# A change to a kernel

A Trainium2 kernel in raw Bass. Each change is traced through the code before it is run; then its result is given, and at the end why.

## The inputs

From the reference program:

~~~python
kernel_name = 'mk_adaln_ffn_d1_seqx_r8_2e0ff6'
~~~

The reference program's inputs, by name, type and shape:

~~~text
x: float32 [128, 32, 512]
itok_B_3_7: int32 [128]
L0_cond_A: float32 [8, 512, 16]
L0_cond_B: float32 [8, 16, 512]
L0_ffn_gate_w: int32 [1376, 512]
L0_ffn_gate_s: float32 [1376, 1]
L0_ffn_up_w: int32 [1376, 512]
L0_ffn_up_s: float32 [1376, 1]
L0_ffn_down_w: int32 [512, 1376]
L0_ffn_down_s: float32 [512, 1]
~~~

## The kernel

This version passes the check below. Lines that stand in the diff are not repeated here, as marked.

~~~python
from contextlib import ExitStack
import numpy as np
import concourse.bass as bass
from concourse import mybir
F32 = mybir.dt.float32
F32R = mybir.dt.float32r
BF16 = mybir.dt.bfloat16
I32 = mybir.dt.int32
ALU = mybir.AluOpType
ACT = mybir.ActivationFunctionType
AX = mybir.AxisListType
P = 128
NB, TOK, D = 128, 32, 512
NA, R = 8, 16
F = 1376
HALVES, SLOTS = 2, 4
TERMS = 4
PER = P // TOK
NG = NB // PER
DC = D // P
CW = 512
CHUNKS = [(c, min(CW, F - c)) for c in range(0, F, CW)]
NC = len(CHUNKS)
AGW = 2 * F
# ... lines 25 to 33 stand in the diff
    k = np.zeros((P, NCONST * P), np.float32)
    def put(n, m):
        k[:, n * P:(n + 1) * P] = m
    put(IDENT, np.eye(P))
    src = np.arange(P)
    half, slot, rank = src // (SLOTS * R), src // R % SLOTS, src % R
    dst = np.arange(P)
    dhalf, term, drank = dst // (TERMS * R), dst // R % TERMS, dst % R
    same = (half[:, None] == dhalf) & (rank[:, None] == drank)
    put(WHI, same & (term % 2 == 0))
    put(WLO, same & (term % 2 == 1))
    for s in range(SLOTS):
        put(SELHI + s, same & (slot[:, None] == s) & (term // 2 == 0))
        put(SELLO + s, same & (slot[:, None] == s) & (term // 2 == 1))
# ... lines 48 to 55 stand in the diff
        engine.wait_ge(sem, count)
def over_groups(engine, group):
    for k in range(UNROLL):
        group(0, k)
    with engine.Fori(1, NG // UNROLL - 1) as turn:
        for k in range(UNROLL):
            group(turn * UNROLL, k)
    for k in range(UNROLL):
        group(NG - UNROLL, k)
def program(nc, x, ids, lora_a, lora_b, gate_w, gate_s, up_w, up_s, down_w, down_s, consts, out):
    with ExitStack() as ctx:
        def sb(name, shape, dt):
            return ctx.enter_context(nc.sbuf_tensor(name, shape, dt))
        def sem(name):
            return ctx.enter_context(nc.semaphore(name))
        kb = sb("consts_bf", [P, NCONST * P], BF16)
# ... lines 72 to 78 stand in the diff
        adapter_of_row = kf[:, ADAPTER * P:ADAPTER * P + 1]
        def selector(n):
            return kr[:, (n - WHI) * P:(n - WHI + 1) * P]
        ids_col = sb("ids_col", [P, 1], I32)
        ids_row = sb("ids_row", [P, NB], I32)
        slot_col = sb("slot_col", [P, 1], I32)
        slot_row = sb("slot_row", [P, NB], I32)
        key_col = sb("key_col", [P, 1], F32)
        key_row = sb("key_row", [P, NB], F32)
        before = sb("before", [P, NB], F32)
        place = sb("place", [P, 1], F32)
        ids_f = sb("ids_f", [P, 1], F32)
        permute = sb("permute", [P, NB], F32)
        ids_wide = sb("ids_wide", [P, P], F32)
# ... lines 93 to 99 stand in the diff
        a_lo = sb("a_lo", [P, DC, P], F32R)
        b_nat = sb("b_nat", [P, D], F32)
        bt = sb("bt", [P, DC, P], F32)
        scales = sb("scales", [P, AGW], F32)
        down_scale = sb("down_scale", [P, D], F32)
# ... lines 105 to 113 stand in the diff
        xt = sb("xt", [P, D], F32)
        um = sb("um", [P, P], F32)
# ... lines 116 to 122 stand in the diff
        h_lo = sb("h_lo", [P, 2, CW], F32R)
        y = sb("y", [P, 2, D], F32)
        bank = [ctx.enter_context(nc.psum_tensor(f"bank{n}", [P, CW], F32)) for n in range(8)]
# ... lines 126 to 134 stand in the diff
        NW = 2 * NC + DC
        w_in = [sem(f"w_in{n}") for n in range(NW)]
        sort_step, consts_ready = sem("sort_step"), sem("consts_ready")
        permute_ready, sorted_ready, order_ready = sem("permute_ready"), sem("sorted_ready"), sem("order_ready")
        bt_ready, bt_copied = sem("bt_ready"), sem("bt_copied")
        a_split = sem("a_split")
        wt_ready, wt_copied = sem("wt_ready"), [sem("wt_copied_dve"), sem("wt_copied_act")]
        ag_ready, ag_scaled, ag_hi_ready, ag_lo_ready = sem("ag_ready"), sem("ag_scaled"), sem("ag_hi_ready"), sem("ag_lo_ready")
        sel_ready, sel_copied = sem("sel_ready"), [sem("sel_copied_dve"), sem("sel_copied_act")]
        x_loaded = [sem(f"x_loaded{k}") for k in range(UNROLL)]
# ... lines 145 to 151 stand in the diff
        y_stored = [sem("y_stored0"), sem("y_stored1")]
        def w_block(n):
            if n < 2 * NC:
                return D, blocks_of(CHUNKS[n // 2][1])
            return F, [(0, P)]
        def w_parts(n):
            width, tiles = w_block(n)
            full = sum(size == P for _, size in tiles)
            parts = [(P, 0, full * width)]
            if full < len(tiles):
                parts.append((tiles[-1][1], full * width, width))
            return parts
        def wt_copies():
            for n in range(NW):
                for q in range(DC if n < 2 * NC else NC):
# ... lines 167 to 174 stand in the diff
            sp.dma_start(ids_row[:, :], ids.rearrange("(o b) -> o b", o=1).to_broadcast([P, NB])).then_inc(ids_in, 16)
            sp.dma_start(ids_col[:, :], ids.rearrange("(b o) -> b o", o=1)).then_inc(ids_in, 16)
            sp.dma_start(kb[:, 0:WHI * P], consts[:, 0:WHI * P]).then_inc(sort_consts_in, 16)
            for c in range(DC):
                sp.dma_start(a_f[:, c, :].rearrange("p (i r) -> p i r", i=NA),
                             lora_a[:, c * P:(c + 1) * P, :].rearrange("i p r -> p i r")).then_inc(a_in, 16)
            sp.dma_start(b_nat[:, :], lora_b.rearrange("i r d -> (i r) d")).then_inc(b_in, 16)
            sp.dma_start(scales[:, 0:F], gate_s.rearrange("f o -> o f").to_broadcast([P, F])).then_inc(scales_in, 16)
            sp.dma_start(scales[:, F:AGW], up_s.rearrange("f o -> o f").to_broadcast([P, F])).then_inc(scales_in, 16)
            sp.dma_start(down_scale[:, :], down_s.rearrange("d o -> o d").to_broadcast([P, D])).then_inc(scales_in, 16)
            sp.dma_start(kb[:, WHI * P:NCONST * P], consts[:, WHI * P:NCONST * P]).then_inc(consts_in, 16)
            rows_in = x.rearrange("b n d -> (b n) d")
            rows_out = out.rearrange("b n d -> (b n) d")
            def batches_of(g):
                return [sp.value_load(order[0:1, bass.ds(g * PER + j, 1)], min_val=0, max_val=NB - 1) for j in range(PER)]
            def load_x(base, k, ahead):
                slot = (k + ahead) % UNROLL
                batches = batches_of(base + (k + ahead))
                if not (isinstance(base, int) and base + k + ahead < UNROLL):
                    sp.wait_ge(res_ready, base + (k + ahead + 1 - UNROLL))
                for j, b in enumerate(batches):
                    sp.dma_start(x_in[j * TOK:(j + 1) * TOK, slot, :], rows_in[bass.ds(b * TOK, TOK), :]).then_inc(x_loaded[slot], 16)
            def store_y(base, k, back):
                g = base + (k - back)
                half = (k - back) % 2
                batches = batches_of(g)
                sp.wait_ge(res_ready, g + 1)
                for j, b in enumerate(batches):
                    sp.dma_start(rows_out[bass.ds(b * TOK, TOK), :], y[j * TOK:(j + 1) * TOK, half, :]).then_inc(y_stored[half], 16)
            sp.wait_ge(order_ready, 1)
            load_x(0, 0, 0)
            load_x(0, 0, 1)
            def group(base, k):
                last = isinstance(base, int) and base + k + 2 >= NG
                if not last:
                    load_x(base, k, 2)
                if not (isinstance(base, int) and base + k == 0):
                    store_y(base, k, 1)
            over_groups(sp, group)
            store_y(NG - UNROLL, UNROLL - 1, 0)
            for half in range(2):
                sp.wait_ge(y_stored[half], 16 * PER * NG // 2)
        @block.gpsimd
        def _(pool):
            for n in range(NW):
                if n >= NBF:
                    pool.wait_ge(wt_ready, WT_FIRST[n - NBF + 1])
                if n < 2 * NC:
                    src = gate_w if n % 2 == 0 else up_w
                    f0 = CHUNKS[n // 2][0]
                    for rows, c0, cols in w_parts(n):
                        r0, tiles = f0 + c0 // D * P, cols // D
                        pool.dma_start(w_bf[0:rows, n % NBF, c0:c0 + cols].rearrange("p (t d) -> p t d", t=tiles),
                                       src[r0:r0 + rows * tiles, :].rearrange("(t p) d -> p t d", t=tiles)).then_inc(w_in[n], 16)
# ... lines 229 to 248 stand in the diff
            add_residual(NG - UNROLL, UNROLL - 1, 0)
# ... lines 250 to 256 stand in the diff
                    engine.wait_ge(ag_ready, n - 1)
                copy(gt[:, n % 2, q, 0:width], src[:, 0:width]).then_inc(wt_copied[engine_no], 1)
            else:
                c = n - 2 * NC
                tiles = blocks_of(CHUNKS[q][1])
                full = sum(size == P for _, size in tiles)
                k0 = CHUNKS[q][0] // P
                last = copy(down_t[:, k0:k0 + full, c * P:(c + 1) * P],
                            src[:, 0:full * P].rearrange("p (t d) -> p t d", t=full))
                if full < len(tiles):
                    size = tiles[-1][1]
                    last = copy(down_t[0:size, k0 + full, c * P:(c + 1) * P], src[0:size, full * P:(full + 1) * P])
                last.then_inc(wt_copied[engine_no], 1)
        def sel_copy(engine_no, engine, copy, m):
            n, s = divmod(m, SLOTS)
            f0, width = CHUNKS[n // 2]
# ... lines 273 to 289 stand in the diff
                return nc.scalar.activation(dst, src, ACT.Copy)
# ... lines 291 to 301 stand in the diff
                copy(xt[:, :], xt_ps[:, :]).then_inc(xt_copied, 1)
# ... lines 303 to 309 stand in the diff
            def split_hi(s, par):
                act.wait_ge(ht_ready, s + 1)
                reached(act, down_done, s - 1)
                copy(h_hi[:, par, :], ht_ps[:, :]).then_inc(hi_ready, 1)
            def group(base, k):
                g = base + k
                final = isinstance(base, int) and g + 1 == NG
                for c in range(NC):
                    s, par = g * NC + c, (NC * k + c) % 2
                    if c == 0 and not final:
                        copy_xt(g + 1)
                    if c == 2 and not final:
                        copy_w(g + 1, (k + 1) % 2)
                    width = CHUNKS[c][1]
                    act.wait_ge(gu_ready, s + 1)
                    reached(act, h_ready, s - 1)
                    nc.scalar.activation(silu[:, par, 0:width], gate_ps[par][:, 0:width], ACT.Silu).then_inc(silu_ready, 1)
                    if not (isinstance(s, int) and s == 0):
                        split_hi(s - 1, 1 - par)
            over_groups(act, group)
            split_hi(NG * NC - 1, (NG * NC - 1) % 2)
        @block.vector
        def _(dve):
            steps = [0]
            def then(instruction):
                steps[0] += 1
                instruction.then_inc(sort_step, 1)
                dve.wait_ge(sort_step, steps[0])
            dve.wait_ge(ids_in, 32)
            then(nc.vector.tensor_scalar(slot_row[:, :], ids_row[:, :], SLOTS - 1, None, ALU.bitwise_and))
            then(nc.vector.tensor_scalar(slot_col[:, :], ids_col[:, :], SLOTS - 1, None, ALU.bitwise_and))
            dve.wait_ge(sort_consts_in, 16)
            then(nc.vector.tensor_copy(kf[:, :], kb[:, 0:WHI * P]))
            then(nc.vector.scalar_tensor_tensor(key_row[:, :], slot_row[:, :], float(NB), iota, ALU.mult, ALU.add))
            then(nc.vector.scalar_tensor_tensor(key_col[:, :], slot_col[:, :], float(NB), batch_no[:, 0:1], ALU.mult, ALU.add))
            then(nc.vector.tensor_copy(ids_f[:, :], ids_col[:, :]))
            then(nc.vector.tensor_scalar(before[:, :], key_row[:, :], key_col[:, 0:1], None, ALU.is_lt))
# ... lines 347 to 378 stand in the diff
                src = u_ps.rearrange("p (j t) -> p j t", j=PER)
                dve.wait_ge(u_ready, g + 1)
                reached(dve, u_split, g)
                nc.vector.tensor_tensor(um[:, :].rearrange("p (j t) -> p j t", j=PER), src, mask, ALU.mult).then_inc(um_ready, 1)
                reached(dve, w_ready, g)
                dve.wait_ge(um_ready, g + 1)
                nc.vector.tensor_copy(u_hi[:, :], um[:, :]).then_inc(u_hi_ready, 1)
                dve.wait_ge(u_hi_ready, g + 1)
                nc.vector.tensor_tensor(u_lo[:, :], um[:, :], u_hi[:, :], ALU.subtract).then_inc(u_split, 1)
            split_u(0, 0, 0)
            def split_lo(s, par):
                dve.wait_ge(hi_ready, s + 1)
                nc.vector.tensor_tensor(h_lo[:, par, :], ht_ps[:, :], h_hi[:, par, :], ALU.subtract).then_inc(lo_ready, 1)
            def scale_y(base, k, back):
                g, half = base + (k - back), (k - back) % 2
                dve.wait_ge(down_done, NC * (g + 1))
                if not isinstance(g, int) or g >= 2:
                    dve.wait_ge(y_stored[half], 8 * PER * (base + (k - back - half)))
                nc.vector.tensor_tensor(y[:, half, :], y_ps[:, :], down_scale[:, :], ALU.mult).then_inc(y_scaled, 1)
            def group(base, k):
                g = base + k
                final = isinstance(base, int) and g + 1 == NG
                for c in range(NC):
                    s, par = g * NC + c, (NC * k + c) % 2
                    if c == 1 and not final:
                        split_u(base, k, 1)
                    if c == 2 and not (isinstance(g, int) and g == 0):
                        scale_y(base, k, 1)
                    width = CHUNKS[c][1]
                    dve.wait_ge(silu_ready, s + 1)
                    reached(dve, ht_ready, s - 1)
                    nc.vector.tensor_tensor(h[:, par, 0:width], silu[:, par, 0:width], up_ps[par][:, 0:width],
                                            ALU.mult).then_inc(h_ready, 1)
                    if not (isinstance(s, int) and s == 0):
                        split_lo(s - 1, 1 - par)
            over_groups(dve, group)
            split_lo(NG * NC - 1, (NG * NC - 1) % 2)
            scale_y(NG - UNROLL, UNROLL - 1, 0)
        @block.tensor
        def _(pe):
            pe.wait_ge(permute_ready, 1)
            nc.tensor.matmul(uw_ps[:, 0:NB], batch_no, permute[:, :], start=True, stop=True)
            nc.tensor.matmul(uw_ps[:, NB:2 * NB], ids_wide[:, :], permute[:, :], start=True, stop=True).then_inc(sorted_ready, 1)
            pe.wait_ge(b_in, 16)
# ... lines 423 to 436 stand in the diff
                            last = nc.tensor.transpose(dst[:, o:o + size], w_bf[0:size, n % NBF, at:at + P],
                                                       ident_bf[0:size, 0:size])
                    else:
                        for t, (o, size) in enumerate(blocks_of(CHUNKS[q][1])):
                            at = CHUNKS[q][0] + o
                            last = nc.tensor.transpose(dst[0:size, t * P:(t + 1) * P], w_bf[:, n % NBF, at:at + size],
                                                       ident_bf)
                    last.then_inc(wt_ready, 1)
            def ag_products(n):
# ... lines 446 to 479 stand in the diff
                reached(pe, xt_copied, g)
                for c in range(DC):
                    last = nc.tensor.transpose(xt_ps[:, c * P:(c + 1) * P], x_in[:, slot, c * P:(c + 1) * P], ident)
                last.then_inc(xt_ready, 1)
            def down_ranks(g):
                pe.wait_ge(xt_copied, g + 1)
                reached(pe, u_split, g)
                for c in range(DC):
                    last = nc.tensor.matmul(u_ps, bt[:, c, :], xt[:, c * P:(c + 1) * P], start=(c == 0), stop=(c == DC - 1))
                last.then_inc(u_ready, 1)
            def spread_u(g):
                pe.wait_ge(u_split, g + 1)
# ... lines 492 to 528 stand in the diff
                for o, size in blocks_of(CHUNKS[c][1]):
                    last = nc.tensor.transpose(ht_ps[0:size, o:o + P], h[:, par, o:o + size], ident)
                last.then_inc(ht_ready, 1)
            def down(g, s, par, c):
                pe.wait_ge(lo_ready, s + 1)
                if c == 0:
                    reached(pe, y_scaled, g)
                tiles = blocks_of(CHUNKS[c][1])
                for o, size in tiles:
                    n = (CHUNKS[c][0] + o) // P
                    for part in (h_lo, h_hi):
                        last = nc.tensor.matmul(y_ps[:, :], part[0:size, par, o:o + P], down_t[0:size, n, :],
                                                start=(n == 0 and part is h_lo),
                                                stop=(c == NC - 1 and o == tiles[-1][0] and part is h_hi))
                last.then_inc(down_done, 1)
            def group(base, k):
# ... lines 545 to 552 stand in the diff
                        if c == 0:
                            transpose_x(base, k, 1)
                        elif c == 1:
# ... lines 556 to 562 stand in the diff
                        down(g if c == 2 else g - 1, s - 2, par, (c - 2) % NC)
            over_groups(pe, group)
            S = NG * NC
            transpose_h(S - 1, (S - 1) % 2, NC - 1)
            down(NG - 1, S - 2, S % 2, NC - 2)
            down(NG - 1, S - 1, (S - 1) % 2, NC - 1)
def kernel(x, itok_B_3_7, L0_cond_A, L0_cond_B, L0_ffn_gate_w, L0_ffn_gate_s, L0_ffn_up_w, L0_ffn_up_s,
           L0_ffn_down_w, L0_ffn_down_s):
    import concourse.bacc as bacc
    from concourse.bass_utils import run_bass_kernel_spmd
    arrays = {"x_in_dram": x, "ids_dram": itok_B_3_7, "lora_a_dram": L0_cond_A, "lora_b_dram": L0_cond_B,
              "gate_w_dram": L0_ffn_gate_w, "gate_s_dram": L0_ffn_gate_s, "up_w_dram": L0_ffn_up_w,
              "up_s_dram": L0_ffn_up_s, "down_w_dram": L0_ffn_down_w, "down_s_dram": L0_ffn_down_s,
              "consts_dram": constants()}
    arrays = {name: np.ascontiguousarray(a) for name, a in arrays.items()}
    nc = bacc.Bacc("TRN2", target_bir_lowering=False, num_devices=1)
    aps = [nc.dram_tensor(name, a.shape, mybir.dt.from_np(a.dtype), kind="ExternalInput").ap() for name, a in arrays.items()]
    out = nc.dram_tensor("out_dram", (NB, TOK, D), F32, kind="ExternalOutput").ap()
    program(nc, *aps, out)
    r = run_bass_kernel_spmd(nc, [arrays], core_ids=[0])
    return r.results[0]["out_dram"]
~~~

## The check

Each version is built for the chip and then run in the instruction-level simulator with its race detector on. The run must end, and the outputs must be finite and agree with the reference within bounds. A version can fail by a data race, a semaphore race, a deadlock, NaN or inf, wrong values, a read of memory that it has not written, or a refusal by the build. The simulator fills memory that was never written with NaN and refuses most reads of bytes that still belong to an earlier tile. The race detector takes semaphore waits and drains, with what follows from them, as order. Queue order serves between TensorE's matmuls and transposes, except in the row-tile case below; on another engine it does not order a compute instruction's write after an earlier compute instruction's read, whatever the distance. It also counts as data races, when nothing orders them, two engines on one PSUM bank and 32-partition quadrant, reads included; two matmuls from different row tiles of one tiling mode into one bank and quadrant; and two Pool instructions in which different Q7 cores both read or both write the same 16 partitions, the cores being counted from each operand's start partition. A wait on an engine's compute instruction covers its earlier compute instructions. Most reads of SBUF or PSUM bytes last written under another tensor's name are refused, padding included.

## Change 1, to the kernel above

~~~diff
--- before.py
+++ after.py
@@ -25,9 +25,8 @@
 UNROLL = 4
 IOTA, BNUM, IDENT, ADAPTER, WHI, WLO, SELHI = 0, 1, 2, 3, 4, 5, 6
 SELLO = SELHI + SLOTS
-BLOCKS = SELLO + SLOTS
-NSEL = BLOCKS - WHI
-NCONST = BLOCKS + PER
+NCONST = SELLO + SLOTS
+NSEL = NCONST - WHI
 def blocks_of(width):
     return [(o, min(P, width - o)) for o in range(0, width, P)]
 def constants():
@@ -48,8 +47,6 @@
     put(IOTA, np.arange(P)[None, :])
     put(BNUM, np.arange(P)[:, None])
     put(ADAPTER, (src // R)[:, None])
-    for j in range(PER):
-        put(BLOCKS + j, dst[None, :] // TOK == j)
     return k.astype(mybir.dt.np(BF16))
 def reached(engine, sem, count):
     if not isinstance(count, int) or count > 0:
@@ -72,7 +69,6 @@
         kf = sb("consts_f32", [P, WHI * P], F32)
         kr = sb("selectors", [P, NSEL * P], F32R)
         ident_bf = kb[:, IDENT * P:(IDENT + 1) * P]
-        batch_blocks = kb[:, BLOCKS * P:NCONST * P]
         iota = kf[:, IOTA * P:(IOTA + 1) * P]
         batch_no = kf[:, BNUM * P:(BNUM + 1) * P]
         ident = kf[:, IDENT * P:(IDENT + 1) * P]
@@ -93,7 +89,9 @@
         order = sb("order", [1, NB], I32)
         sorted_ids = sb("sorted_ids", [1, NB], I32)
         sorted_slots = sb("sorted_slots", [1, NB], I32)
-        meets = sb("meets", [1, NG], I32)
+        routes = sb("routes", [1, NG, 2], I32)
+        slots_wide = sb("slots_wide", [P, NB], I32)
+        slot_mask = sb("slot_mask", [P, SLOTS, NB], F32)
         adapter_mask = sb("adapter_mask", [P, NB], F32)
         a_f = sb("a_f", [P, DC, P], F32)
         a_hi = sb("a_hi", [P, DC, P], F32R)
@@ -105,9 +103,9 @@
         NBF = 4
         w_bf = sb("w_bf", [P, NBF, 4 * D], BF16)
         gt = sb("gt", [P, 2, DC, CW], F32R)
-        ag = sb("ag", [P, CW], F32)
-        ag_hi = sb("ag_hi", [P, CW], F32R)
-        ag_lo = sb("ag_lo", [P, CW], F32R)
+        ag = sb("ag", [P, 2, CW], F32)
+        ag_hi = sb("ag_hi", [P, 2, CW], F32R)
+        ag_lo = sb("ag_lo", [P, 2, CW], F32R)
         ag_all = sb("ag_all", [P, SLOTS * AGW], F32R)
         down_t = sb("down_t", [P, len(blocks_of(F)), D], F32R)
         x_in = sb("x_in", [P, UNROLL, D], F32)
@@ -116,7 +114,7 @@
         u_hi = sb("u_hi", [P, P], F32R)
         u_lo = sb("u_lo", [P, P], F32R)
         w = sb("w", [P, 2, P], F32R)
-        w_diag = sb("w_diag", [P, 2, PER * P], F32R)
+        w_slot = sb("w_slot", [P, 2, SLOTS, P], F32R)
         silu = sb("silu", [P, 2, CW], F32)
         h = sb("h", [P, 2, CW], F32)
         h_hi = sb("h_hi", [P, 2, CW], F32R)
@@ -126,9 +124,9 @@
         gate_ps, up_ps = [bank[0], bank[2]], [bank[1], bank[3]]
         ht_ps, y_ps, xt_ps, uw_ps = bank[4], bank[5], bank[6], bank[7]
         u_ps, w_ps = uw_ps[:, 0:P], uw_ps[:, P:2 * P]
-        wt_ps = bank[0:4]
-        ag_ps = bank[4:6]
-        sel_ps = bank[6:8]
+        wt_ps = [bank[m][:, 0:CW // 2].bitcast(BF16) for m in range(3)]
+        ag_ps = bank[3]
+        sel_ps = bank[4:6]
         sort_consts_in = sem("sort_consts_in")
         consts_in, ids_in, a_in, b_in = sem("consts_in"), sem("ids_in"), sem("a_in"), sem("b_in")
         scales_in = sem("scales_in")
@@ -145,7 +143,7 @@
         xt_ready, xt_copied = sem("xt_ready"), sem("xt_copied")
         u_ready, um_ready, u_hi_ready, u_split = sem("u_ready"), sem("um_ready"), sem("u_hi_ready"), sem("u_split")
         w_ready, w_copied = sem("w_ready"), sem("w_copied")
-        diag_ready = sem("diag_ready")
+        parts_ready = sem("parts_ready")
         gu_ready, silu_ready, h_ready = sem("gu_ready"), sem("silu_ready"), sem("h_ready")
         ht_ready, hi_ready, lo_ready = sem("ht_ready"), sem("hi_ready"), sem("lo_ready")
         down_done, y_scaled, res_ready = sem("down_done"), sem("y_scaled"), sem("res_ready")
@@ -167,8 +165,11 @@
                     yield n, q
         WT = list(wt_copies())
         WT_FIRST = [WT.index((n, 0)) for n in range(NW)] + [len(WT)]
+        DEAL = (0, 1, 1, 0, 1, 1, 0, 1)
+        def dealt(m):
+            return DEAL[m % len(DEAL)]
         def copied_by(engine_no, count):
-            return (count + 1 - engine_no) // 2
+            return sum(dealt(m) == engine_no for m in range(count))
         block = ctx.enter_context(nc.Block())
         @block.sync
         def _(sp):
@@ -229,20 +230,22 @@
                 else:
                     r0 = (n - 2 * NC) * P
                     pool.dma_start(w_bf[:, n % NBF, 0:F], down_w[r0:r0 + P, :]).then_inc(w_in[n], 16)
-            pool.wait_ge(consts_in, 16)
-            def lay_diagonal(g, par):
+            def part_slots(base, k, ahead):
+                g, par = base + (k + ahead), (k + ahead) % 2
+                mask = slot_mask[:, :, bass.ds(g * PER, PER)].unsqueeze(3).to_broadcast([P, SLOTS, PER, TOK])
                 pool.wait_ge(w_copied, g + 1)
-                nc.gpsimd.tensor_tensor(w_diag[:, par, :].rearrange("p (j m) -> p j m", j=PER),
-                                        w[:, par, :].unsqueeze(1).to_broadcast([P, PER, P]),
-                                        batch_blocks.rearrange("p (j m) -> p j m", j=PER), ALU.mult).then_inc(diag_ready, 1)
+                nc.gpsimd.tensor_tensor(w_slot[:, par, :, :].rearrange("p s (j t) -> p s j t", j=PER),
+                                        w[:, par, :].rearrange("p (j t) -> p j t", j=PER).unsqueeze(1)
+                                        .to_broadcast([P, SLOTS, PER, TOK]), mask, ALU.mult).then_inc(parts_ready, 1)
             def add_residual(base, k, back):
                 half, slot = (k - back) % 2, (k - back) % UNROLL
                 pool.wait_ge(y_scaled, base + (k - back + 1))
                 nc.gpsimd.tensor_tensor(y[:, half, :], y[:, half, :], x_in[:, slot, :], ALU.add).then_inc(res_ready, 1)
-            lay_diagonal(0, 0)
+            pool.wait_ge(order_ready, 2)
+            part_slots(0, 0, 0)
             def group(base, k):
                 if not (isinstance(base, int) and base + k + 1 == NG):
-                    lay_diagonal(base + (k + 1), (k + 1) % 2)
+                    part_slots(base, k, 1)
                 if not (isinstance(base, int) and base + k == 0):
                     add_residual(base, k, 1)
             over_groups(pool, group)
@@ -250,7 +253,7 @@
         def wt_copy(engine_no, engine, copy, m):
             n, q = WT[m]
             engine.wait_ge(wt_ready, m + 1)
-            src = wt_ps[m % 4][:, 0:CW // 2].bitcast(BF16)
+            src = wt_ps[m % 3]
             if n < 2 * NC:
                 width = CHUNKS[n // 2][1]
                 if n >= 2:
@@ -273,17 +276,18 @@
             at = s * AGW + n % 2 * F + f0
             engine.wait_ge(sel_ready, m + 1)
             copy(ag_all[:, at:at + width], sel_ps[m % 2][:, 0:width]).then_inc(sel_copied[engine_no], 1)
-        def prepare(engine_no, engine, copy, ag_stage):
-            for n in range(NW):
-                for m in range(WT_FIRST[n], WT_FIRST[n + 1]):
-                    if m % 2 == engine_no:
-                        wt_copy(engine_no, engine, copy, m)
-                if 2 <= n <= 2 * NC + 1:
-                    for m in range((n - 2) * SLOTS, (n - 1) * SLOTS):
-                        if m % 2 == engine_no:
+        def prepare(engine_no, engine, copy, ag_stage, ag_low):
+            for n in range(-1, NW):
+                if n + 1 < NW:
+                    for m in range(WT_FIRST[n + 1], WT_FIRST[n + 2]):
+                        if dealt(m) == engine_no:
+                            wt_copy(engine_no, engine, copy, m)
+                ag_stage(n)
+                if 1 <= n <= 2 * NC:
+                    for m in range((n - 1) * SLOTS, n * SLOTS):
+                        if dealt(m) == engine_no:
                             sel_copy(engine_no, engine, copy, m)
-                if 1 <= n <= 2 * NC:
-                    ag_stage(n - 1)
+                ag_low(n)
         @block.scalar
         def _(act):
             def copy(dst, src):
@@ -291,11 +295,12 @@
             act.wait_ge(bt_ready, 1)
             copy(bt[:, :, :].rearrange("p c m -> p (c m)"), bank[6][:, :]).then_inc(bt_copied, 1)
             def ag_stage(n):
-                width = CHUNKS[n // 2][1]
-                act.wait_ge(ag_scaled, n + 1)
-                reached(act, sel_ready, n * SLOTS)
-                copy(ag_hi[:, 0:width], ag[:, 0:width]).then_inc(ag_hi_ready, 1)
-            prepare(1, act, copy, ag_stage)
+                if 0 <= n < 2 * NC:
+                    width = CHUNKS[n // 2][1]
+                    act.wait_ge(ag_scaled, n + 1)
+                    reached(act, sel_ready, (n - 1) * SLOTS)
+                    copy(ag_hi[:, n % 2, 0:width], ag[:, n % 2, 0:width]).then_inc(ag_hi_ready, 1)
+            prepare(1, act, copy, ag_stage, lambda n: None)
             def copy_xt(g):
                 act.wait_ge(xt_ready, g + 1)
                 reached(act, u_ready, g)
@@ -303,7 +308,7 @@
             def copy_w(g, par):
                 act.wait_ge(w_ready, g + 1)
                 reached(act, gu_ready, NC * (g - 1))
-                reached(act, diag_ready, g - 1)
+                reached(act, parts_ready, g - 1)
                 copy(w[:, par, :], w_ps).then_inc(w_copied, 1)
             copy_xt(0)
             copy_w(0, 0)
@@ -347,32 +352,42 @@
             then(nc.vector.tensor_reduce(place[:, :], before[:, :], AX.X, ALU.add))
             nc.vector.tensor_scalar(ids_wide[:, :], iota, 0.0, ids_f[:, 0:1], ALU.mult, ALU.add)
             nc.vector.tensor_scalar(permute[:, :], iota, place[:, 0:1], None, ALU.is_equal).then_inc(permute_ready, 1)
-            dve.wait_ge(consts_in, 16)
-            nc.vector.tensor_copy(kr[:, :], kb[:, WHI * P:BLOCKS * P]).then_inc(consts_ready, 1)
             dve.wait_ge(sorted_ready, 1)
             nc.vector.tensor_copy(order[:, :], uw_ps[0:1, 0:NB]).then_inc(order_ready, 1)
             then(nc.vector.tensor_copy(sorted_ids[:, :], uw_ps[0:1, NB:2 * NB]))
             then(nc.vector.tensor_scalar(sorted_slots[:, :], sorted_ids[:, :], SLOTS - 1, None, ALU.bitwise_and))
-            nc.vector.tensor_scalar(adapter_mask[:, :], uw_ps[:, NB:2 * NB], adapter_of_row, None,
-                                    ALU.is_equal)
             by_group = sorted_slots[:, :].rearrange("o (g j) -> o g j", j=PER)
-            nc.vector.tensor_tensor(meets[:, :], by_group[:, :, 0], by_group[:, :, PER - 1], ALU.not_equal).then_inc(order_ready, 1)
+            nc.vector.tensor_copy(routes[:, :, 0], by_group[:, :, 0])
+            nc.vector.tensor_tensor(routes[:, :, 1], by_group[:, :, PER - 1], by_group[:, :, 0], ALU.subtract)
+            nc.vector.tensor_scalar(adapter_mask[:, :], uw_ps[:, NB:2 * NB], adapter_of_row, None, ALU.is_equal)
+            then(nc.vector.tensor_copy(slots_wide[:, :], uw_ps[:, NB:2 * NB]))
+            then(nc.vector.tensor_scalar(slots_wide[:, :], slots_wide[:, :], SLOTS - 1, None, ALU.bitwise_and))
+            for slot in range(SLOTS):
+                last = nc.vector.tensor_scalar(slot_mask[:, slot, :], slots_wide[:, :], float(slot), None, ALU.is_equal)
+            last.then_inc(order_ready, 1)
             dve.wait_ge(a_in, 16 * DC)
             then(nc.vector.tensor_copy(a_hi[:, :, :], a_f[:, :, :]))
             nc.vector.tensor_tensor(a_lo[:, :, :], a_f[:, :, :], a_hi[:, :, :], ALU.subtract).then_inc(a_split, 1)
             def ag_stage(n):
-                f0, width = CHUNKS[n // 2]
-                at = n % 2 * F + f0
                 if n == 0:
+                    dve.wait_ge(consts_in, 16)
+                    nc.vector.tensor_copy(kr[:, :], kb[:, WHI * P:NCONST * P]).then_inc(consts_ready, 1)
                     dve.wait_ge(scales_in, 48)
-                dve.wait_ge(ag_ready, n + 1)
-                reached(dve, ag_lo_ready, n)
-                nc.vector.tensor_tensor(ag[:, 0:width], ag_ps[n % 2][:, 0:width], scales[:, at:at + width],
-                                        ALU.mult).then_inc(ag_scaled, 1)
+                if 0 <= n < 2 * NC:
+                    f0, width = CHUNKS[n // 2]
+                    at = n % 2 * F + f0
+                    dve.wait_ge(ag_ready, n + 1)
+                    reached(dve, ag_lo_ready, n - 1)
+                    nc.vector.tensor_tensor(ag[:, n % 2, 0:width], ag_ps[:, 0:width], scales[:, at:at + width],
+                                            ALU.mult).then_inc(ag_scaled, 1)
+            def ag_low(n):
+                if not 0 <= n < 2 * NC:
+                    return
+                par, width = n % 2, CHUNKS[n // 2][1]
                 dve.wait_ge(ag_hi_ready, n + 1)
-                nc.vector.tensor_tensor(ag_lo[:, 0:width], ag[:, 0:width], ag_hi[:, 0:width],
+                nc.vector.tensor_tensor(ag_lo[:, par, 0:width], ag[:, par, 0:width], ag_hi[:, par, 0:width],
                                         ALU.subtract).then_inc(ag_lo_ready, 1)
-            prepare(0, dve, nc.vector.tensor_copy, ag_stage)
+            prepare(0, dve, nc.vector.tensor_copy, ag_stage, ag_low)
             def split_u(base, k, ahead):
                 g = base + (k + ahead)
                 mask = adapter_mask[:, bass.ds(g * PER, PER)].unsqueeze(2).to_broadcast([P, PER, TOK])
@@ -423,14 +438,13 @@
             for c in range(DC):
                 last = nc.tensor.transpose(bank[6][:, c * P:(c + 1) * P], b_nat[:, c * P:(c + 1) * P], ident)
             last.then_inc(bt_ready, 1)
-            pe.wait_ge(consts_ready, 1)
             def wt_transposes(n):
                 pe.wait_ge(w_in[n], 16 * len(w_parts(n)))
                 for m in range(WT_FIRST[n], WT_FIRST[n + 1]):
                     q = WT[m][1]
-                    if m >= 4:
-                        pe.wait_ge(wt_copied[m % 2], copied_by(m % 2, m - 3))
-                    dst = wt_ps[m % 4][:, 0:CW // 2].bitcast(BF16)
+                    if m >= 3:
+                        pe.wait_ge(wt_copied[dealt(m - 3)], copied_by(dealt(m - 3), m - 2))
+                    dst = wt_ps[m % 3]
                     if n < 2 * NC:
                         for t, (o, size) in enumerate(blocks_of(CHUNKS[n // 2][1])):
                             at = t * D + q * P
@@ -446,34 +460,33 @@
                 if n == 0:
                     pe.wait_ge(a_split, 1)
                 width = CHUNKS[n // 2][1]
-                reached(pe, ag_scaled, n - 1)
+                reached(pe, ag_scaled, n)
                 for e in range(2):
                     pe.wait_ge(wt_copied[e], copied_by(e, WT_FIRST[n + 1]))
                 for q in range(DC):
                     for part in (a_lo, a_hi):
-                        last = nc.tensor.matmul(ag_ps[n % 2][:, 0:width], part[:, q, :], gt[:, n % 2, q, 0:width],
+                        last = nc.tensor.matmul(ag_ps[:, 0:width], part[:, q, :], gt[:, n % 2, q, 0:width],
                                                 start=(q == 0 and part is a_lo), stop=(q == DC - 1 and part is a_hi))
                 last.then_inc(ag_ready, 1)
             def spread(n):
                 width = CHUNKS[n // 2][1]
+                if n == 0:
+                    pe.wait_ge(consts_ready, 1)
                 pe.wait_ge(ag_lo_ready, n + 1)
                 for s in range(SLOTS):
                     m = n * SLOTS + s
                     if m >= 2:
-                        pe.wait_ge(sel_copied[m % 2], copied_by(m % 2, m - 1))
-                    elif m == 0:
-                        pe.wait_ge(bt_copied, 1)
-                    else:
-                        pe.wait_ge(order_ready, 2)
-                    nc.tensor.matmul(sel_ps[m % 2][:, 0:width], selector(SELHI + s), ag_hi[:, 0:width], start=True, stop=False)
-                    nc.tensor.matmul(sel_ps[m % 2][:, 0:width], selector(SELLO + s), ag_lo[:, 0:width],
+                        pe.wait_ge(sel_copied[dealt(m - 2)], copied_by(dealt(m - 2), m - 1))
+                    nc.tensor.matmul(sel_ps[m % 2][:, 0:width], selector(SELHI + s), ag_hi[:, n % 2, 0:width], start=True, stop=False)
+                    nc.tensor.matmul(sel_ps[m % 2][:, 0:width], selector(SELLO + s), ag_lo[:, n % 2, 0:width],
                                      start=False, stop=True).then_inc(sel_ready, 1)
-            for n in range(NW):
-                wt_transposes(n)
-                if 2 <= n <= 2 * NC + 1:
-                    spread(n - 2)
+            for n in range(-1, NW):
+                if n + 1 < NW:
+                    wt_transposes(n + 1)
+                if 0 <= n < 2 * NC:
+                    ag_products(n)
                 if 1 <= n <= 2 * NC:
-                    ag_products(n - 1)
+                    spread(n - 1)
             def transpose_x(base, k, ahead):
                 g, slot = base + (k + ahead), (k + ahead) % UNROLL
                 pe.wait_ge(x_loaded[slot], 16 * (base + (k + ahead - slot)) + 16 * PER)
@@ -492,37 +505,40 @@
                 reached(pe, w_copied, g)
                 nc.tensor.matmul(w_ps, selector(WHI), u_hi[:, :], start=True, stop=False)
                 nc.tensor.matmul(w_ps, selector(WLO), u_lo[:, :], start=False, stop=True).then_inc(w_ready, 1)
+            pe.wait_ge(bt_copied, 1)
+            pe.wait_ge(order_ready, 2)
+            transpose_x(0, 0, 0)
+            down_ranks(0)
+            spread_u(0)
             for e in range(2):
                 pe.wait_ge(sel_copied[e], copied_by(e, 2 * NC * SLOTS))
                 pe.wait_ge(wt_copied[e], copied_by(e, len(WT)))
-            transpose_x(0, 0, 0)
-            down_ranks(0)
-            spread_u(0)
-            def gate_up(base, k, c, slots):
+            def gate_up(base, k, c, route):
                 g = base + k
                 s, par = g * NC + c, (NC * k + c) % 2
                 f0, width = CHUNKS[c]
-                first_slot, mixed = slots
+                first_slot, meets = route
                 def products(lhs, slot, start, stop):
                     for kind, dst in ((0, gate_ps[par]), (1, up_ps[par])):
-                        last = nc.tensor.matmul(dst[:, 0:width], lhs,
-                                                ag_all[:, bass.ds(slot * AGW + (kind * F + f0), width)],
-                                                start=start, stop=stop)
+                        at = slot * AGW + (kind * F + f0)
+                        last = nc.tensor.matmul(dst[:, 0:width], lhs, ag_all[:, bass.ds(at, width)], start=start, stop=stop)
                     if stop:
                         last.then_inc(gu_ready, 1)
-                with pe.If(mixed == 0):
+                with pe.If(meets == 0):
                     if c == 0:
                         pe.wait_ge(w_copied, g + 1)
                     reached(pe, h_ready, s - 1)
                     products(w[:, k % 2, :], first_slot, True, True)
                 with pe.Else():
-                    each = [pe.value_load(sorted_slots[0:1, bass.ds(g * PER + j, 1)], min_val=0, max_val=SLOTS - 1)
-                            for j in range(PER)]
                     if c == 0:
-                        pe.wait_ge(diag_ready, g + 1)
+                        pe.wait_ge(parts_ready, g + 1)
                     reached(pe, h_ready, s - 1)
-                    for j in range(PER):
-                        products(w_diag[:, k % 2, j * P:(j + 1) * P], each[j], j == 0, j == PER - 1)
+                    for slot in range(SLOTS):
+                        products(w_slot[:, k % 2, slot, :], slot, slot == 0, slot == SLOTS - 1)
+            routes_held = [[pe.alloc_register(f"route{par}{n}") for n in range(2)] for par in range(2)]
+            def load_route(g, par):
+                pe.load(routes_held[par], routes[0:1, bass.ds(g, 1), :])
+            load_route(0, 0)
             def transpose_h(s, par, c):
                 pe.wait_ge(h_ready, s + 1)
                 reached(pe, lo_ready, s)
@@ -545,8 +561,7 @@
                 g = base + k
                 final = isinstance(base, int) and g + 1 == NG
                 first = isinstance(base, int) and g == 0
-                slots = (pe.value_load(sorted_slots[0:1, bass.ds(g * PER, 1)], min_val=0, max_val=SLOTS - 1),
-                         pe.value_load(meets[0:1, bass.ds(g, 1)], min_val=0, max_val=1))
+                route = [pe.snap(r, min_val=0, max_val=SLOTS - 1) for r in routes_held[k % 2]]
                 for c in range(NC):
                     s, par = g * NC + c, (NC * k + c) % 2
                     if not final:
@@ -556,7 +571,9 @@
                             down_ranks(g + 1)
                         else:
                             spread_u(g + 1)
-                    gate_up(base, k, c, slots)
+                    gate_up(base, k, c, route)
+                    if c == 1 and not final:
+                        load_route(g + 1, (k + 1) % 2)
                     if not (first and c == 0):
                         transpose_h(s - 1, 1 - par, (c - 1) % NC)
                     if not (first and c < 2):
~~~

### Trace

1. The hunks, in order.
- Constants: `BLOCKS` is removed; `NCONST = SELLO + SLOTS` = 14 and `NSEL` = 10. `batch_blocks` goes.
- SBUF: `meets` becomes `routes [1,32,2]`; `slots_wide` and `slot_mask` are new; `ag`, `ag_hi`, `ag_lo` get two halves; `w_diag` becomes `w_slot [P,2,4,128]`.
- PSUM: `wt_ps` on banks 0-2, `ag_ps` on bank 3, `sel_ps` on banks 4-5.
- Semaphores: `diag_ready` becomes `parts_ready`; `DEAL` assigns copies to engines.
- Pool: `part_slots` replaces `lay_diagonal`, behind `order_ready` 2 instead of `consts_in`.
- `prepare`, `ag_stage`, `ag_low`: a new order and new counts; in `copy_w` only `diag_ready` becomes `parts_ready`.
- Vector: `kr` is written later; routes and slot masks are made.
- PE: preparation is reordered, first-group work moves up, routes sit in registers, and the mixed branch walks slots.

2. Constants. `kr` held `BLOCKS - WHI` = 10 matrices and still holds 10. `kf` holds 0 to 3. The last selector is `SELLO+3` = 13, which is `kr` block 9. The early PE transposes use `ident` and `ident_bf`, both below `WHI`; `permute_ready` follows Vector's wait on `sort_consts_in` and its `kf` write. The first `selector` read is in `spread(0)`, which now opens with `pe.wait_ge(consts_ready, 1)`. `spread_u(0)` comes later. Nothing reads `kr` too early.

3. Space. Three arrays grow by 2048 bytes each, slot masks add 2048, `slots_wide` 512, `routes` 128; `kb` shrinks by 1024. Growth is 7808 bytes. The large tensors named total about 191 KB (`ag_all` 44032, `down_t` 22528, `w_bf` and `gt` 16384 each, the rest smaller), below about 208 KiB usable. It closes with more than 20 KB to spare.

4. `DEAL` counts. Does PE wait for the right copy? For transpose m, bank m%3 was last used by m-3. `wt_copied[dealt(m-3)]` must reach `copied_by(dealt(m-3), m-2)`, the number of that engine's copies among 0..m-3. Trip m=3: engine 0, count over {0} = 1. Trip m=7: dealt(4)=1, copies {1,2,4} = 3. Last, m=35: copy 32, dealt 0, is included in range(33). Each engine walks m upward, so the count includes m-3. The selector banks use m-2 with `copied_by(..., m-1)`, the same form. Both hold.

5. Preparation order, NC=3, NW=10. PE: n=-1 transposes block 0; n=0 transposes block 1, then `ag_products(0)`; n=1 transposes block 2, then products 1, then spread 0. Copiers: n=-1 copies block 0; n=0 copies block 1, then ag stage 0 and low 0; n=1 copies block 2, then stage 1, sel copies 0..3, low 1.
Can a cycle form at block 2? Its copies wait `ag_ready` 1, from products 0, already issued. PE's transpose 11 waits for copy 8, which is reachable. Stage 1 needs `ag_ready` 2, and products 1 precede spread 0. Spread 0 needs `ag_lo_ready` 1, from trip 0. ACT stage 1 has `reached(sel_ready, 0)`, no wait.
Middle trip n=4: ACT needs `sel_ready` 12, from spread 2 at PE's n=3. PE's transposes for block 5 need copiers past trip 3, whose sel copies come from that same spread 2.
End: n=6 has spread 5 and sel copies 20..23, and blocks 7 to 9 need only copies. No cycle.

6. Buffers of the ag pipeline. `ag[:,0]` is rewritten at n=2 after `ag_lo_ready` 1; low 0 itself followed `ag_hi_ready` 1, so both readers finished. `ag_hi[:,0]` at n=2 waits `sel_ready` 4, so spread 0 finished, and `ag_scaled` 3 implies low 0 finished. `ag_lo[:,0]` at n=2 waits `ag_hi_ready` 3, which carries `sel_ready` 4. `gt[:,n%2]` waits `ag_ready` n-1, which is products n-2. Bank 3 is reused by products n after `ag_scaled` n. All close.

7. Banks at the handover. Bank 6 held `bt`; `transpose_x(0,0,0)` now follows `pe.wait_ge(bt_copied, 1)`. Bank 7 held the sorted tables; the last Vector read is the `slots_wide` copy, before the mask that raises `order_ready` to 2, for which PE waits. Banks 0-5 are freed by the final `sel_copied` and `wt_copied` waits. Does bank 3 have its own wait? Vector's last sel copy is m=22 (dealt(22)=0), after `ag_stage(5)`, so `sel_copied[0]` covers that read.

8. The moved first-group work. `transpose_x` → `xt_copied`, which ACT raises after its prepare; every PE instruction that prepare needs has already been issued. `down_ranks(0)` → `split_u(0,0,0)` after Vector's prepare → `spread_u(0)`. The chain runs forward only.

9. Vector's tables. `sorted_slots` is made through `then`, so `by_group` reads are ordered. The two `routes` writes hit alternate words. The copy into `slots_wide` and the in-place AND are both in `then`, so the masks read finished data; the Trainium skill says queue order alone gives stale same-engine reads, and here waits stand between. `uw_ps[:, NB:2NB]` holds each sorted id on all 128 partitions, because `ids_wide` is constant along its columns. Ids are small integers, exact in fp32. `adapter_mask` precedes later `then` waits on the same engine, so `split_u` is ordered.

10. `part_slots`. Output, `w` view and mask are all [128,4,4,32]: three free dims, all SBUF, so Pool is legal. `slot_mask` is complete at `order_ready` 2. Row t of batch j gets `w` where the slot of sorted batch g*4+j equals s. Summing `w_slot[s].T @ ag_all[s]` over four slots gives each row its own slot exactly once. Is `w_slot` rewritten too soon? Group g waits `w_copied` g+1; ACT had waited `gu_ready` NC*(g-1), so group g-2's products ended. `w` itself waits `parts_ready` g-1, covering Pool's read for g-2. Both are right.

11. Routes. Slots are sorted by key, so last minus first lies in 0..3, within the snap bound, and zero means one slot. `load_route(0,0)` follows `order_ready` 2. In group k, registers of parity k%2 are snapped at the top; the load at c=1 writes the other parity, so `gate_up` at c=2 still sees its own route. Group 3 of a loop trip loads parity 0 for the next trip's k=0. After turn 6, k=3, the index is 28, and the final group loads nothing. Is a stale value possible? Each use passes through a fresh `snap`, issued after that load. The load names two registers and two contiguous int32 words; its builder form is not printed elsewhere, a small remaining risk.

12. The mixed branch. Gate and up go to different banks, slot 0 starts, slot 3 stops, and `gu_ready` rises once, as in the other branch. It waits `parts_ready` g+1, which implies `w_copied` g+1, so `down_ranks(g+1)` at c=1 cannot meet ACT's read of bank 7. The column start is at most 3*2752+1376+1024, with width 352, ending exactly at 11008, in bounds.

13. Weighing. No ordering fault, cycle or wrong index was met. The riskiest new access is the register pair reloaded while the other pair is in use, closed by `load_route(g + 1, (k + 1) % 2)` against `routes_held[k % 2]`; next is bank 7's reuse, closed by `pe.wait_ge(order_ready, 2)`. The residual doubt is builder acceptance of the two-register load. The forecast is a pass.

Verdict before the run: it passes the check (chance of passing: 83 in 100).

### Result

The version passed the check.

## Why change 1 passed

A near version failed with a data race:

~~~text
PsumBankConflict: PSUM bank conflict (core 0): DVE READ(bank0) and the earlier PE WRITE(bank0) both use PSUM bank 0, partitions 0-31, and nothing orders them: the earlier instruction is PE instruction #14 and engine DVE is only synchronized with PE instructions through #10.
Prior Instruction I-2931 :  PE Matmult out=[dt.bfloat16@bank0_set+896:[[1024, 128], [1, 128]]] in=[dt.bfloat16@consts_bf_set+256:[[1792, 128], [1, 128]], dt.bfloat16@w_bf_set+1664:[[8192, 128], [1, 128]]] start_tensor_calc=True stop_tensor_calc=True is_transpose=True tile_size=(128, 128) tile_position=(0, 0)  update:S[wt_ready]++1
[cut]
~~~

From that version to this one (the hunks that bear on the fault; 2 others are left out):

~~~diff
--- before.py
+++ after.py
@@ -125,6 +125,6 @@
         ht_ps, y_ps, xt_ps, uw_ps = bank[4], bank[5], bank[6], bank[7]
         u_ps, w_ps = uw_ps[:, 0:P], uw_ps[:, P:2 * P]
-        wt_ps = [bank[m // 2][:, m % 2 * (CW // 2):(m % 2 + 1) * (CW // 2)].bitcast(BF16) for m in range(4)]
-        ag_ps = bank[2:4]
+        wt_ps = [bank[m][:, 0:CW // 2].bitcast(BF16) for m in range(3)]
+        ag_ps = bank[3]
         sel_ps = bank[4:6]
         sort_consts_in = sem("sort_consts_in")
@@ -254,5 +254,5 @@
             n, q = WT[m]
             engine.wait_ge(wt_ready, m + 1)
-            src = wt_ps[m % 4]
+            src = wt_ps[m % 3]
             if n < 2 * NC:
                 width = CHUNKS[n // 2][1]
@@ -443,7 +443,7 @@
                 for m in range(WT_FIRST[n], WT_FIRST[n + 1]):
                     q = WT[m][1]
-                    if m >= 4:
-                        pe.wait_ge(wt_copied[dealt(m - 4)], copied_by(dealt(m - 4), m - 3))
-                    dst = wt_ps[m % 4]
+                    if m >= 3:
+                        pe.wait_ge(wt_copied[dealt(m - 3)], copied_by(dealt(m - 3), m - 2))
+                    dst = wt_ps[m % 3]
                     if n < 2 * NC:
                         for t, (o, size) in enumerate(blocks_of(CHUNKS[n // 2][1])):
~~~

The closest risk is a weight transpose landing in a bank that a copier still reads. The change uses `wt_ps = [bank[m][:, 0:CW // 2].bitcast(BF16) for m in range(3)]`, so transposes m, m+1 and m+2 lie in banks of their own. A bank is used again only after `pe.wait_ge(wt_copied[dealt(m - 3)], copied_by(dealt(m - 3), m - 2))`.

The near version packed four tiles by `bank[m // 2]`, two to a bank, and waited only for copy m-4. Tiles 0 and 1 shared bank 0. The message's PE write is at `bank0_set+896` from `w_bf_set+1664`: 896 = 512 + 384 and 1664 = 3*512 + 128, so it is the last piece of transpose 1. The DVE read is likely copy 0, since `dealt(0)` is 0 and it waits only for `wt_ready` 1. PE #10 fits: two sort matmuls, four `bt` transposes and four pieces of transpose 0; transpose 1 ends at #14.

The deciding rule, in the message and the Trainium skill's PSUM page, is that two engines need order per bank and 32-partition quadrant, even at disjoint columns. The skill reports such collisions as hardware errors with wrong reads, so the near version would be at risk on a chip; not run there.

The trace in hindsight. The forecast was right. Step 4 decided it: bank m%3 was last used by m-3, and PE waits for that very copy; m=3 gives 1, m=7 gives 3, and m=35 includes copy 32. Step 6 closes bank 3 through `reached(pe, ag_scaled, n)`. Step 13 ranked the route registers and bank 7 as riskiest, while the near run points at the weight banks, which step 4 had already closed. Step 11 rested on a guess that the builder takes a load into two registers; the result settles that for the build and the simulator.

To carry over. When PSUM tiles are repacked, map each tile to its bank and check that every engine still reading any column of that bank is awaited before PE writes there; a wait per half-bank tile is not enough.
